# A change to a kernel

A Trainium2 kernel in raw Bass. Each change is traced through the code before it is run; then its result is given, and at the end why.

## The inputs

The reference program's inputs, by name, type and shape:

~~~text
x: float32 [6250, 128]
src: int32 [200000]
dst: int32 [200000]
edge_type_200: int32 [200000]
L0_gnn_emb_rel: float32 [200, 128]
L0_gnn_loop_weight: float32 [128, 128]
L0_gnn_attn_fc_w: float32 [128, 384]
L0_gnn_attn_fc2_w: float32 [1, 128]
L1_gnn_rel_embed: float32 [200, 128]
L1_gnn_W_r1: float32 [128, 128]
L1_gnn_W_sl1: float32 [128, 128]
L1_gnn_W_el1: float32 [128, 128]
L1_gnn_W_r2: float32 [128, 128]
L1_gnn_W_sl2: float32 [128, 128]
L1_gnn_W_el2: float32 [128, 128]
~~~

## The kernel

This version passes the check below. Parts that the changes do not touch are left out, as marked.

~~~python
from contextlib import ExitStack, contextmanager
import concourse.bass as bass
from concourse import mybir
F32 = mybir.dt.float32
BF16 = mybir.dt.bfloat16
I32 = mybir.dt.int32
I16 = mybir.dt.int16
ALU = mybir.AluOpType
ACT = mybir.ActivationFunctionType
AX = mybir.AxisListType.X
P = 128
N, D, R, E = 6250, 128, 200, 200000
R2 = R - P
TN = 125
NT = N // TN
# ... lines 16 to 20 left out
EP = 125
# ... lines 22 to 25 left out
G = 5
KG = N // G
TG = TN // G
GC = 2
GW = GC * P // GRAN
# ... lines 31 to 33 left out
HI = NT
CW = G * HI
GROUPS = (4, 4, 4, 4, 3, 3, 3)
JB = max(GROUPS)
BT = len(GROUPS)
GROUP_AT = [sum(GROUPS[:j_]) for j_ in range(BT)]
BCH = JB * GC
HGR = 32
NHG = KGP // HGR
HNODES = HGR * G
# ... lines 44 to 55 left out
NBK = 2
RD = 4
HS = HI + 2
HH = HS // 2
RD_WORDS = HH * TN
ND3 = 3 * D
# ... lines 62 to 72 left out
GT = 4
GSIZES = (4,) * 11 + (2,) * 3
GAT = [sum(GSIZES[:g_]) for g_ in range(len(GSIZES) + 1)]
NGR = len(GSIZES)
# ... lines 77 to 83 stand in the diff
    for k_ in range(3 if t_ >= THIRD else 2):
        best = None
        for g_ in range(NGR - 1):
            w_ = GSIZES[g_]
            n_ = min(SLENS[k_] * GT // w_, t_ + (1, 1 if t_ >= THIRD else 2, 2)[k_] - DONE_U[g_])
            if GAT[g_ + 1] + (k_ == 0) <= t_ and n_ * w_ >= 2 * GT and STRETCH.get((t_, k_ - 1), (NGR,))[0] != g_ \
                    and (best is None or n_ * w_ > best[0] * GSIZES[best[1]]):
                best = (n_, g_)
        if best is None:
            break
        n_, g_ = best
        STRETCH[t_, k_] = (g_, DONE_U[g_], DONE_U[g_] + n_)
        DONE_U[g_] += n_
STRETCHES = list(STRETCH)
HELD, HELD_AT, HELD_TO = [], {}, {}
for key_ in STRETCHES:
    g_, u_, e_ = STRETCH[key_]
    nu_ = NU * GT // GSIZES[g_]
    for i_ in range(-(-(e_ - u_) // nu_)):
        HELD_AT[key_ + (i_,)] = len(HELD)
        HELD.append((key_, g_, u_ + i_ * nu_, min(u_ + i_ * nu_ + nu_, e_)))
    HELD_TO[key_] = len(HELD)
def tiles_of(g):
    return range(GAT[g], GAT[g + 1])
PIECES, GROUP_TO = [], []
for g_ in range(NGR):
    each_ = RD_WORDS // (TN * len(tiles_of(g_)))
    for u_ in range(DONE_U[g_], HS, each_):
        PIECES.append((0, g_, u_, min(u_ + each_, HS)))
    GROUP_TO.append(len(PIECES))
LOWER = len(PIECES)
for t_ in range(NT):
# ... lines 116 to 121 stand in the diff
SEQ["types", 0] = len(SEQ)
SEQ["turned", 0] = len(SEQ)
for t_ in range(NT):
    if t_ + 1 < NT:
        for k_ in range(QK):
            SEQ["dr", t_ + 1, k_] = len(SEQ)
    if t_ == 0:
        SEQ["types", 1] = len(SEQ)
        SEQ["turned", 1] = len(SEQ)
        for b_ in range(NGB):
            SEQ["idx", b_] = len(SEQ)
# ... lines 133 to 143 stand in the diff
    def __init__(self, eng, sem, passed):
        self.passed = passed
        self.eng, self.sem, self.base, self.count = eng, sem, 0, 0
    def link(self, ins):
# ... lines 148 to 154 left out
    def turns(self, turn, each, turns):
# ... lines 156 to 158 left out
        assert self.count == each, (self.count, each)
        self.base, self.count = outer + turns * each, 0
def build(nc, x, src, dst, etype, emb_rel, loop_w, fc_w, fc2_w, rel_emb, W_r, W_sl, W_el, out):
    ctx = ExitStack()
    with ctx:
# ... lines 164 to 167 left out
        def dram(name, shape, dt):
            return nc.dram_tensor(name, shape, dt, kind="Internal").ap()
# ... lines 170 to 173 left out
        counts = dram("counts", (NT, P, HS * TN), BF16)
# ... lines 175 to 179 left out
        arena = sb("arena", [P, AW])
        at_ = [0]
        def here(word):
            at_[0] = word
        def carve(shape, dt=F32):
            n = 1
            for d_ in shape[1:]:
                n *= d_
            size = n
            n = n if dt in (F32, I32) else -(-n // 2)
            v_ = arena[:, at_[0]:at_[0] + n]
            at_[0] += n
            assert at_[0] <= AW, at_[0]
            if dt != F32:
                v_ = v_.bitcast(dt)[:, 0:size]
            names = "abcd"[:len(shape) - 1]
            if len(names) > 1:
                v_ = v_.rearrange("p (%s) -> p %s" % (" ".join(names), " ".join(names)), **dict(zip(names[1:], shape[2:])))
            return v_
        hs0 = carve([P, NT, ND3], BF16)
        acc = carve([P, NT, D])
        ROWS_AT = at_[0]
        rows = carve([P, 2, C, HW])
        TOH_AT = at_[0]
        toh = carve([P, C, R], BF16)
        HOTB_AT = at_[0]
        here(TOH_AT)
        hot = carve([P, HOTS, TN])
        assert at_[0] <= HOTB_AT
        here(HOTB_AT)
        hotb = carve([P, C, P], BF16)
        LIST_AT = at_[0]
# ... lines 212 to 215 left out
        AT_AT = at_[0]
        AT = carve([P, HI, TN], BF16)
        OHM_AT = at_[0]
        ohm = carve([P, 2, BCH, CW], BF16)
        ohl = carve([P, 2, BCH, P], BF16)
        ctb = carve([P, 2, 2, TN], BF16)
# ... lines 222 to 227 stand in the diff
        wfc = carve([P, ND3])
        embr = carve([P, 2, D])
        relr = carve([P, 2, D])
        relT = carve([P, R])
        assert at_[0] <= 9600
        here(9600)
# ... lines 234 to 238 left out
        vb = carve([P, ND3])
        IDX_AT = 16000 - 2 * KGP
        SRC_AT = at_[0]
        srcl = carve([P, EW], I32)
        REC_AT = at_[0]
# ... lines 244 to 246 left out
        assert at_[0] <= 16000
        here(REC_AT)
        recs = carve([P, NS, 2 * GRAN])
        assert at_[0] <= REC_AT + 3200
        here(IDX_AT)
        idx = carve([P, KGP, 2 * GC], BF16)
        here(AT_AT)
        qf = carve([P, EW])
        here(1536)
        recw = carve([P, NGB, GW, 2 * GRAN])
        recc = carve([P, 2, 2, GW * GRAN])
        assert at_[0] <= 8200
        here(LIST_AT)
        xin = carve([P, NT, D])
        assert at_[0] <= AT_AT
        here(HOTB_AT)
        viol = carve([P, EW])
        here(TOH_AT)
        prod = carve([P, XP, D])
        assert at_[0] <= HOTB_AT
        here(AT_AT)
# ... lines 268 to 274 left out
        here(OHM_AT)
        ohh = carve([P, NS, NHG], BF16)
        olt = carve([P, NS, HGR + 2], BF16)
        here(ROWS_AT)
        hs1 = carve([P, NT, ND3], BF16)
        hs = [hs0, hs1]
        here(HOTB_AT)
# ... lines 282 to 284 left out
        assert at_[0] <= LIST_AT
        here(LIST_AT)
        ring = carve([P, RD, RD_WORDS], BF16)
        assert at_[0] <= AT_AT
# ... lines 289 to 299 left out
        idx2 = sb("idx2", [P, 2, 2, TG * GC * 2], BF16)
# ... lines 301 to 340 left out
        wall = sb("wall", [P, 2, ND3])
        wlp = sb("wlp", [P, D + 2])
        relW = sb("relW", [P, 2, 2, ND3], BF16)
# ... lines 344 to 354 left out
        pair = [ctx.enter_context(nc.psum_tensor(f"pair{i}", [P, 1024], F32)) for i in range(NBK)]
# ... lines 356 to 362 left out
        S = {}
        spare = ("u_done th_ready th_ps cf_ready cf_ps z_ready w_ready wm acc_c fin pb ev oh hotT_ready hot_ready ct_done cte at_stored "
# ... lines 365 to 367 left out
        def s(name):
            if name not in S:
                S[name] = s(spare.pop()) if name.startswith("g_") else sem(name)
            return S[name]
        def seq(*key):
            return SEQ[key]
# ... lines 374 to 381 left out
        def groups_of(n, w):
            two = pair[n % NBK]
            if w == 4:
                return two[:, :].rearrange("p (b f) -> p b f", b=2)[:, :, 0:2 * CW].rearrange("p b (d h) -> p h b d", h=HI)
            return two[:, 0:2 * CW].rearrange("p (d h) -> p h d", h=HI), two[:, 512:512 + CW].rearrange("p (d h) -> p h d", h=HI)
# ... lines 387 to 389 left out
        def sp_shared(sp):
# ... lines 391 to 407 left out
            sp.dma_start(tst[0:1, 0, 0:NT + 1], starts[0:KG + 1:TG].rearrange("(a t) -> a t", a=1),
# ... lines 409 to 425 left out
        def sp_fast(sp):
# ... lines 427 to 438 left out
            def load_wide(t, first):
                if t >= 1:
                    sp.wait_ge(s("pb"), seq("dr", t - 1, QK - 1) + 1)
                for a, w in ((d16, dB), (e16, eB)):
                    sp.dma_start(w[:], a[bass.ds(first, WIN)].partition_broadcast(P)).then_inc(s("ld_wide"), 16)
            def reshape_terms(t):
                sp.wait_ge(s("ev"), seq("dr", t, QK - 1) + 1)
                for b in range(QB):
                    sp.dma_start(drs[t % 2, :, b * QK * QW:(b + 1) * QK * QW], drow[GRAN * b:GRAN * b + 3].rearrange("p k w -> p (k w)"))\
                        .then_inc(s("dr_stored"), 16)
                sp.wait_ge(s("dr_stored"), 16 * QB * (t + 1))
                if t >= 1:
# ... lines 451 to 462 stand in the diff
            def load_held(t, k, i):
                if (t, k, i) not in HELD_AT:
                    return
                n = HELD_AT[t, k, i]
                key, g, u0, u1 = HELD[n]
# ... lines 468 to 480 stand in the diff
                             counts[tiles[0]:tiles[-1] + 1, :, u0 * TN:u1 * TN].rearrange("t p f -> p t f"))\
                    .then_inc(s("ring%d" % (m % RD)), 16)
            f1 = window(1)
            load_sources(1, f1)
# ... lines 485 to 496 left out
            for t in range(NT):
# ... lines 498 to 511 left out
                if t < NT - 1:
                    store_x1(t)
                load_held(t, 1, 2)
                load_held(t, 2, 0)
# ... lines 516 to 521 stand in the diff
        def pool_shared(pool):
            pool.iota(iota_i[:], [[1, 256]], base=0, channel_multiplier=0).then_inc(s("iotas"), 1)
            pool.iota(thr_i[:], [[TN, NT + 1]], base=0, channel_multiplier=0).then_inc(s("iotas"), 1)
            pool.iota(kcol_i[:], [[CW * GB, NGB]], base=0, channel_multiplier=CW).then_inc(s("iotas"), 1)
# ... lines 526 to 558 left out
        def act_shared(act):
# ... lines 560 to 562 left out
            for d_, s_ in ((relr[0:P, 0, :], rel_emb[0:P]), (relr[0:R2, 1, :], rel_emb[P:R]),
                           (wall[:, 0, 0:D], W_el[0]), (wall[:, 0, D:2 * D], W_sl[0]), (wall[:, 0, 2 * D:ND3], W_r[0]),
                           (wall[:, 1, 0:D], W_el[1]), (wall[:, 1, D:2 * D], W_sl[1]), (wall[:, 1, 2 * D:ND3], W_r[1])):
                act.dma_start(d_, s_).then_inc(s("ld_wgt"), 16)
            act.wait_ge(s("ld_dst"), 48)
            act.activation(d16s[0:EP], dall[0:EP], ACT.Copy, bias=SHIFT).then_inc(s("d16_ready"), 1)
            for k in range(NXP):
                act.wait_ge(s("ld_x%d" % k), 32)
                act.activation(xs[0:EP, k * XP:(k + 1) * XP, 0:D], xin[0:EP, k * XP:(k + 1) * XP, :], ACT.Copy).then_inc(s("xs_copied"), 1)
            act.wait_ge(s("ld_et"), 32)
            act.activation(e16s[0:EP], etl[0:EP], ACT.Copy, bias=SHIFT).then_inc(s("e16_ready"), 1)
        def act_evac(act, n, o, i):
            act.wait_ge(s("pb"), n + 1)
            act.activation(o, i, ACT.Copy).then_inc(s("ev"), 1)
        def act_fast(act):
            def terms(t):
                if t >= 1:
                    act.wait_ge(s("dr_stored"), 16 * QB * t)
                for k in range(QK):
                    n = seq("dr", t, k)
                    act_evac(act, n, drow[0:99, k, :], slot(n)[0:99, 0:QW])
            def types_in(t):
                n = seq("types", t)
                act_evac(act, n, ctd[0:TN, :], slot(n)[0:TN, 0:R])
            def types(t):
                n = seq("turned", t)
# ... lines 589 to 610 stand in the diff
            def roots(t):
                act.wait_ge(s("var"), t + 1)
                act.activation(nv[0:TN, 1, :], nv[0:TN, 0, :], ACT.Sqrt).then_inc(s("rs1"), 1)
            def node_t(t):
                n = seq("node", t)
                act.wait_ge(s("hT"), t + 1)
                act.activation(nT[:, 1, 0:TN], slot(n)[:, 0:TN], ACT.Copy).then_inc(s("hTc"), 1)
            def node_a(k, t):
# ... lines 619 to 624 stand in the diff
                    act.activation(hs1[0:TN, t, 0:D], b_[0:TN, 2 * D:ND3], ACT.Copy, scale=norm[0:TN, t:t + 1]).then_inc(s("h0"), 1)
                if n >= 2:
                    act.wait_ge(s("res_set"), n - 1)
                w = rstd if k == 0 else niso
                act.activation(slt[0:TN, n % 2, :], b_[0:TN, D:2 * D], ACT.Copy, scale=w[0:TN, t:t + 1]).then_inc(s("h0"), 1)
            def node_b(k, t):
                n = k * NT + t
                act.wait_ge(s("r1"), n + 1)
                act.activation(hs[k][0:TN, t, D:2 * D], tmp[0:TN, n % 2, :], ACT.Copy).then_inc(s("h1"), 1)
            def own_turned(t):
                n = seq("node", t)
                act.wait_ge(s("pb"), n + 1)
                act.activation(acc[:, t, 0:TN], slot(n)[:, P:P + TN], ACT.Copy).then_inc(s("ev"), 1)
# ... lines 638 to 645 left out
            act.activation(relT[:], bank[2][:, 0:R], ACT.Copy).then_inc(s("relT_c"), 1)
# ... lines 647 to 650 left out
            for t in range(NT):
# ... lines 652 to 659 left out
                for c in range(C):
# ... lines 661 to 664 left out
                    r = act.activation(hot[:, c % HOTS, :], hotb[:, c, 0:TN], ACT.Copy, scale=wexp[:, c:c + 1])
# ... lines 666 to 669 left out
                if t == 0:
# ... lines 671 to 673 left out
                    for b in range(NGB):
                        n = seq("idx", b)
                        act_evac(act, n, idx[:, b * GB:(b + 1) * GB, :], slot(n)[:, :].rearrange("p (m g) -> p g m", g=GB))
                    for j in range(BT):
                        batch(0, j)
                    node_t(0)
                    node_a(0, 0)
                elif t == NT - 1:
# ... lines 682 to 686 left out
                    for j in range(BT):
                        batch(t, j)
                else:
                    for j in range(3):
                        batch(t, j)
                    roots(t)
                    if t + 1 < NT:
                        types_in(t + 1)
                    batch(t, 3)
                    if t + 1 < NT:
# ... lines 697 to 702 stand in the diff
                if t < NT:
                    node_a(1, t)
                if t >= 1:
                    node_b(1, t - 1)
# ... lines 707 to 719 left out
        def pe_shared(pe):
            pe.wait_ge(s("ld_att"), 16 * 5)
            pe.matmul(bank[0][:, 0:ND3], w2[:, 0:1].broadcast_to([P, P]), wfc[:], start=True, stop=True).then_inc(s("vb_ps"), 1)
# ... lines 723 to 732 left out
        def pe_fast(pe):
# ... lines 734 to 743 left out
            def before(n):
                if n >= NBK:
                    pe.wait_ge(s("ev"), n - NBK + 1)
                return slot(n)
            def terms(t):
                pe.wait_ge(s("hotT_ready"), t + 1)
                for k in range(QK):
                    n = seq("dr", t, k)
# ... lines 752 to 758 left out
                    r.then_inc(s("pb"), 1)
            def types_in(t):
                n = seq("types", t)
# ... lines 762 to 765 left out
                r.then_inc(s("pb"), 1)
            def types(t):
                n = seq("turned", t)
                b_ = before(n)
                pe.wait_ge(s("ev"), seq("types", t) + 1)
                pe.matmul(b_[:, 0:TN], ctd[0:TN, 0:P], identb[0:TN, 0:TN], start=True, stop=True)
                pe.matmul(b_[0:R2, P:P + TN], ctd[0:TN, P:R], identb[0:TN, 0:TN], start=True, stop=True).then_inc(s("pb"), 1)
            def degree(t):
                pe.wait_ge(s("ev"), seq("turned", t) + 1)
                o = sums[0:TN, D + 2:D + 3]
# ... lines 776 to 783 stand in the diff
                    for c in range(GC):
                        r = pe.matmul(group_of(n, gi), ohl[:, sl, gi * GC + c, :], ohm[:, sl, gi * GC + c, :],
                                      start=(c == 0), stop=(c == GC - 1))
                r.then_inc(s("pb"), 1)
            def unit(o, moving, u, start, stop):
                for j in range(3):
                    js = slice(j * D, (j + 1) * D)
                    if u < 2:
                        n_ = (P, R2)[u]
                        w = relW[0:n_, 0, u, js]
                    else:
                        n_ = TN
# ... lines 796 to 819 stand in the diff
                pe.transpose(b_[:, 0:TN], yr[0:TN, t % 2, :], ident[0:TN, 0:TN]).then_inc(s("hT"), 1)
            def x1_node(t):
                pe.wait_ge(s("hTc"), t + 1)
                pe.matmul(half(seq("node", t))[0:TN, 0:ND3], nT[:, 1, 0:TN], wall[:, 0, :], start=True, stop=True).then_inc(s("nm"), 1)
            def own_turned(t):
                pe.wait_ge(s("res_set"), t + 1)
                pe.transpose(slot(seq("node", t))[:, P:P + TN], agg2[0:TN, t % 2, :], ident[0:TN, 0:TN]).then_inc(s("pb"), 1)
# ... lines 827 to 831 left out
            for k in range(2):
                pe.matmul(bank[4 + k][:, 0:D], relT[:, 0:P], wall[:, k, 2 * D:ND3], start=True, stop=True)
                pe.matmul(bank[4 + k][0:R2, D:2 * D], relT[:, P:R], wall[:, k, 2 * D:ND3], start=True, stop=True).then_inc(s("relW_ps"), 1)
            pe.wait_ge(s("relW_used"), 1)
            terms(0)
            types_in(0)
            types(0)
            for t in range(NT):
# ... lines 840 to 846 stand in the diff
                if t + 1 < NT:
# ... lines 848 to 858 stand in the diff
                degree(t)
                for c in range(C):
                    if c % WMG == 0:
                        pe.wait_ge(s("wm"), NWM * t + c // WMG + 1)
# ... lines 863 to 867 left out
                stretch(t, 0, 1)
                if t == 0:
                    types_in(1)
                    types(1)
                    for b in range(NGB):
                        n = seq("idx", b)
                        pe.wait_ge(s("recc_ready"), b + 1)
                        b_ = before(n)
                        for m in range(2 * GC):
                            r = pe.transpose(b_[:, m * P:(m + 1) * P], recc[:, b % 2, m // GC, (m % GC) * P:(m % GC + 1) * P], ident[:])
                        r.then_inc(s("pb"), 1)
                    for j in range(BT):
                        batch(0, j)
                    x1_in(0)
                    x1_node(0)
                elif t == NT - 1:
                    x1_in(t)
                    stretch(t, 0, 2)
                    x1_node(t)
                    for i in range(3):
                        stretch(t, 1, i)
                    own_turned(t)
                    for j in range(BT):
                        batch(t, j)
                        if j < 3:
                            stretch(t, 2, j)
                else:
                    batch(t, 0)
                    stretch(t, 0, 2)
                    for j in range(1, 3):
                        batch(t, j)
                    if t + 1 < NT:
                        types_in(t + 1)
                    batch(t, 3)
                    if t + 1 < NT:
                        types(t + 1)
                    stretch(t, 1, 0)
                    batch(t, 4)
                    if (t, 2) in STRETCH:
                        stretch(t, 1, 1)
                    batch(t, 5)
# ... lines 909 to 914 stand in the diff
                    else:
                        stretch(t, 1, 1)
                    x1_node(t)
                    if (t, 2) in STRETCH:
                        stretch(t, 2, 1)
                    else:
                        stretch(t, 1, 2)
            def node_m(t):
                n = NT + t
                g = GROUP_OF[t]
                if t == GAT[g]:
# ... lines 926 to 929 left out
                pe.matmul(node_bank(t)[0:TN, 0:ND3], hb[:, g % 2, (t - GAT[g]) * TN:(t - GAT[g] + 1) * TN], wall[:, 1, :], start=True, stop=True)\
# ... lines 931 to 934 left out
            for m in range(LOWER):
                k, g, u0, u1 = PIECES[m]
                w = len(tiles_of(g))
                o = per_tile(bank[(1, 6)[g % 2]][:, 0:w * TN], w)
                if u0 == DONE_U[g] and g >= 2:
                    pe.wait_ge(s("sum_read"), g - 1)
                pe.wait_ge(s("ring%d" % (m % RD)), 16 * (m // RD + 1))
                part = ring[:, m % RD, 0:w * (u1 - u0) * TN].rearrange("p (t u d) -> p t u d", t=w, d=TN)
                for u in range(u0, u1):
                    if u == HS - 1 and g == 0:
                        pe.wait_ge(s("hs_ready"), NT)
                    r = unit(o, part[:, :, u - u0, :], u, u == DONE_U[g], u == HS - 1)
                    if u >= DONE_U[g] + 2 and owed and u < u1 - 1:
                        node_m(owed.pop(0))
                r.then_inc(s("piece_done"), 1)
                if u1 == HS:
                    if g == 0:
                        pe.wait_ge(s("ev"), len(SEQ))
# ... lines 953 to 955 left out
            AMID = {6 + 4 * j_: t_ for j_, t_ in enumerate(tiles_of(NGR - 1))}
            for m in range(LOWER, len(PIECES)):
                k, t, u0, u1 = PIECES[m]
                o = bank[4 + t % 2][0:TN, 0:ND3]
                if u0 == 0 and t >= 2:
                    pe.wait_ge(s("sum_read"), NGR + t - 1)
                pe.wait_ge(s("ring%d" % (m % RD)), 16 * (m // RD + 1))
                part = ring[:, m % RD, 0:(u1 - u0) * TN].rearrange("p (u d) -> p u d", d=TN)
                for u in range(u0, u1):
# ... lines 965 to 968 left out
                    if u < 2:
                        n_ = (P, R2)[u]
                        r = pe.matmul(o, part[0:n_, u, :], relW[0:n_, 1, u, :], start=(u == 0), stop=False)
                    else:
                        r = pe.matmul(o, part[0:TN, u - u0, :], hs1[0:TN, u - 2, :], start=False, stop=(u == HS - 1))
                r.then_inc(s("piece_done"), 1)
        def dve_shared(v, link):
# ... lines 976 to 997 left out
            v.tensor_scalar(thr5[:], iota_i[:, 0:HGR + 2], float(G), None, ALU.mult)
# ... lines 999 to 1024 left out
            link(v.tensor_copy(vb[:], bank[0][:, 0:ND3]))
# ... lines 1026 to 1063 left out
        def dve_fast(v, link):
            def first_scores():
                v.wait_ge(s("gath_x"), 16 * C)
                for c0, c1 in ((0, XP), (XP, C)):
                    w = c1 - c0
                    link(v.tensor_tensor(prod[:, 0:w, :], rows[:, 0, c0:c1, 0:D], vb[:, None, 0:D].broadcast_to([P, w, D]), ALU.mult))
                    link(v.tensor_reduce(rows[:, 0, c0:c1, D], prod[:, 0:w, :], AX, ALU.add))
            first_scores()
            for k in range(2):
                v.wait_ge(s("relW_ps"), k + 1)
                for h, n_ in ((0, P), (1, R2)):
                    w = bank[4 + k][0:n_, h * D:(h + 1) * D]
                    parts = [relW[0:n_, k, h, j * D:(j + 1) * D] for j in range(3)]
                    link(v.tensor_copy(parts[0], w))
                    link(v.tensor_tensor(tmp[0:n_, h, :], w, parts[0], ALU.subtract))
                    link(v.tensor_copy(parts[1], tmp[0:n_, h, :]))
                    link(v.tensor_tensor(parts[2], tmp[0:n_, h, :], parts[1], ALU.subtract))
# ... lines 1081 to 1083 left out
            def split(col, parts, n_):
                link(v.tensor_copy(parts[:, 0:1], col))
                link(v.tensor_tensor(dpart[0:n_, 0:1], col, parts[:, 0:1], ALU.subtract))
                link(v.tensor_copy(parts[:, 1:2], dpart[0:n_, 0:1]))
                return v.tensor_tensor(parts[:, 2:3], dpart[0:n_, 0:1], parts[:, 1:2], ALU.subtract)
            for h, n_ in ((0, P), (1, R2)):
                link(v.tensor_tensor(tmp[0:n_, h, :], embr[0:n_, h, :], vb[0:n_, 2 * D:ND3], ALU.mult))
                link(v.tensor_reduce(dpart[0:n_, 1:2], tmp[0:n_, h, :], AX, ALU.add))
                link(split(dpart[0:n_, 1:2], Zr[0:n_, h, 0:3], n_))
            def matches(out_, list_, two):
                shape = [P, WIN // 2, 2]
                return v.tensor_tensor(out_.rearrange("p (j t) -> p j t", t=2), list_.rearrange("p (j t) -> p j t", t=2),
                                       two[:, None, :].broadcast_to(shape), ALU.is_equal)
# ... lines 1097 to 1112 left out
            def paired(hot_, col2, n_):
                w = hot_.shape[-1]
                shape = [P, n_, w // 2, 2]
                return v.tensor_tensor(hot_.rearrange("p c (j t) -> p c j t", t=2),
# ... lines 1117 to 1125 stand in the diff
                v.tensor_copy(et2[:], etw[:, q, :][:, :, None].broadcast_to([P, C, 2]))
                link(v.tensor_scalar(dstB[:], dstw[:, q, :], -BIG, None, ALU.mult))
                if t >= 1:
                    v.wait_ge(s("wm"), NWM * t)
# ... lines 1130 to 1136 stand in the diff
                link(v.tensor_scalar(LS[:], dstB[:], dstB[:, C - 1:C], -1.0, ALU.subtract, ALU.mult))
            def terms(t):
                v.wait_ge(s("ld_dr"), 16 * (t + 1))
                link(v.tensor_tensor(dr[:], drw[:, 0, :], drw[:, 1, :], ALU.add))
                v.tensor_tensor(dr[:], dr[:], drw[:, 2, :], ALU.add).then_inc(s("dr_summed"), 1)
            def weights(t):
                q = t % 2
                if t >= 1:
                    stretch_sum(t - 1, 2 if (t - 1, 2) in STRETCH else 1)
# ... lines 1146 to 1192 left out
            def node_in(k, t):
                n = k * NT + t
                b_ = half(seq("node", t)) if k == 0 else node_bank(t)
# ... lines 1196 to 1198 left out
                if k == 0 and t >= 2:
                    v.wait_ge(s("pb"), seq("node", t - 2) + 1)
# ... lines 1201 to 1204 left out
                r_, hi = b_[0:TN, 2 * D:ND3], hs[k][0:TN, t, 0:D]
# ... lines 1206 to 1209 left out
            def node_out(k, t):
                n = k * NT + t
                v.wait_ge(s("h1"), n + 1)
                v.tensor_tensor(hs[k][0:TN, t, 2 * D:ND3], tmp[0:TN, n % 2, :], hs[k][0:TN, t, D:2 * D], ALU.subtract)\
                    .then_inc(s("hs_ready"), 1)
            def stretch_sum(t, k):
                if (t, k) not in STRETCH:
                    return
                g = STRETCH[t, k][0]
                m = STRETCHES.index((t, k))
                v.wait_ge(s("held_done"), HELD_TO[t, k])
                w = GSIZES[g]
                v.wait_ge(s("ev"), seq("node", GAT[g + 1] - 1) + 1)
                if m >= 1:
                    v.wait_ge(s("st_read"), m)
# ... lines 1225 to 1241 stand in the diff
                v.wait_ge(s("ld_src"), 32)
                a, i_ = qf[0:EP], srcl[0:EP]
                link(v.tensor_scalar(a, i_, 1.0 / TN, -0.496, ALU.mult, ALU.add))
                link(v.tensor_scalar(a, a, TO_WHOLE, TO_WHOLE, ALU.add, ALU.subtract))
                v.scalar_tensor_tensor(recs[0:EP, :, GRAN:2 * GRAN], a.rearrange("p (j r) -> p j r", r=GRAN), -float(TN),
                                       i_.rearrange("p (j r) -> p j r", r=GRAN), ALU.mult, ALU.add)
                v.scalar_tensor_tensor(recs[0:EP, :, 0:GRAN], dall[0:EP].rearrange("p (j r) -> p j r", r=GRAN), float(HI),
# ... lines 1249 to 1251 left out
            prepare_edges(0)
            records()
            terms(0)
            for t in range(NT):
                more = t + 1 < NT
                weights(t)
                if more:
                    prepare_wide(t + 1)
                if t == 0:
                    finalize(0)
                    prepare_edges(1)
                    for b in range(NGB):
                        v.wait_ge(s("ld_rec%d" % b), 16)
                        if b >= 2:
                            v.wait_ge(s("pb"), seq("idx", b - 2) + 1)
# ... lines 1267 to 1271 left out
                    v.wait_ge(s("ev"), seq("idx", NGB - 1) + 1)
                    for j in range(BT):
                        batch(0, j)
                    normalise(0)
                elif t == NT - 1:
                    finalize(t)
                    normalise(t)
                    batch(t, 0)
                    stretch_sum(t, 0)
                    node_in(0, t)
                    batch(t, 1)
                    node_out(0, t)
                    stretch_sum(t, 1)
                    for j in range(2, BT):
                        batch(t, j)
# ... lines 1287 to 1301 stand in the diff
                    terms(t + 1)
            stretch_sum(NT - 1, 2)
            v.wait_ge(s("st_read"), len(STRETCHES))
            def finish(g):
# ... lines 1306 to 1308 left out
                v.wait_ge(s("ev"), seq("node", tiles_of(g)[-1]) + 1)
                if g >= 2:
                    v.wait_ge(s("nm"), NT + GAT[g - 1])
                v.tensor_tensor(per_tile(o, w), per_tile(bank[(1, 6)[g % 2]][:, 0:w * TN], w), acc[:, GAT[g]:GAT[g + 1], 0:TN], ALU.add)\
# ... lines 1313 to 1324 left out
            def layer_sum(t, o):
                b_, n_ = bank[4 + t % 2], norm[0:TN, t:t + 1]
                v.wait_ge(s("piece_done"), LOWER + 2 * t + 2)
                link(v.scalar_tensor_tensor(o, b_[0:TN, 0:D], n_, acc[0:TN, t, :], ALU.mult, ALU.add))
                link(v.scalar_tensor_tensor(o, b_[0:TN, D:2 * D], n_, o, ALU.mult, ALU.add))
                v.scalar_tensor_tensor(o, b_[0:TN, 2 * D:ND3], n_, o, ALU.mult, ALU.add).then_inc(s("sum_read"), 1)
# ... lines 1331 to 1351 left out
        here(0)
# ... lines 1353 to 1373 left out
        g_wfc = carve([P, ND3])
# ... lines 1375 to 1386 left out
        def g_tile(t_, i):
            return t_[:, bass.ds(i, 1), :].rearrange("p a f -> p (a f)")
        def sp_general(sp):
# ... lines 1390 to 1405 left out
            def lists(b, *pairs):
                for a, w in pairs:
# ... lines 1408 to 1441 left out
        def act_general(act):
            def nodes(k):
                with act.Fori(0, NT) as i:
                    act.wait_ge(s("g_tp%d" % k), i + 1)
                    act.activation(nT[:, 0, :], bank[0][:, 0:P], ACT.Copy).then_inc(s("g_xt%d" % k), 1)
            nodes(0)
            with act.Fori(0, NT) as i:
                act.wait_ge(s("g_ct"), 1)
                act.sem_clear(s("g_ct"))
                act.activation(g_cT[:, 0, :], bank[5][:, 0:P], ACT.Copy)
                act.activation(g_cT[0:R2, 1, :], bank[5][0:R2, P:2 * P], ACT.Copy).then_inc(s("g_ctc"), 1)
                act.wait_ge(s("g_er"), 1)
                act.sem_clear(s("g_er"))
                act.activation(g_erT[:, bass.ds(i * TN, TN)], bank[5][:, 2 * P:2 * P + TN], ACT.Copy).then_inc(s("g_ed"), 1)
            with act.Fori(0, NBMAX) as b:
                with act.Fori(0, NT) as i:
                    for g in range(NTG):
# ... lines 1459 to 1462 left out
                        act.activation(g_hotT[:, g * TGRP:g * TGRP + w, :],
                                       bank[g % 2][:, :].bitcast(BF16)[:, 0:w * P].rearrange("p (c e) -> p c e", e=P), ACT.Copy)\
# ... lines 1465 to 1470 left out
                    for c in range(C):
                        r = act.activation(g_hot[:, c, :], g_hotb[:, c, :], ACT.Copy, scale=wexp[:, c:c + 1])
# ... lines 1473 to 1480 left out
        def pe_general(pe):
# ... lines 1482 to 1546 left out
            for k in (1, 2):
# ... lines 1548 to 1555 left out
                with pe.Fori(0, NT) as i:
# ... lines 1557 to 1561 left out
                    pe.matmul(bank[6][0:TN, 0:D], g_sT[:, 0:TN], wall[:, k - 1, 2 * D:ND3], start=True, stop=True).then_inc(s("g_fo"), 1)
        def dve_general(v):
# ... lines 1564 to 1568 left out
            def turn_over(*names):
                for n_ in names:
                    v.sem_clear(s("g_" + n_))
# ... lines 1572 to 1575 left out
            for n_, c_ in (("ld_wgt", 128), ("ld_att", 80), ("ld_src", 32), ("st_l16", 64)):
                v.wait_ge(s(n_), c_)
# ... lines 1578 to 1622 left out
            with v.Fori(0, NT) as i:
                one = bass.ds(i, 1)
                link(v.memset(g_cacc[:], 0.0))
                turn_over()
                with v.Fori(0, NBMAX) as b:
# ... lines 1628 to 1630 left out
                    link(v.tensor_scalar(FS[:], dstw[:, 0, :], thr[:, one], None, ALU.subtract))
# ... lines 1632 to 1641 left out
                v.tensor_scalar(niso[:, one], fin[:, 1:2], 0.0, None, ALU.is_gt)
                v.tensor_scalar(iso[:, one], fin[:, 1:2], 0.0, None, ALU.is_equal)
                link(v.tensor_scalar(degs[:, one], fin[:, 1:2], 1.0, None, ALU.max))
# ... lines 1645 to 1651 left out
            with v.Fori(0, NBMAX) as b:
# ... lines 1653 to 1668 left out
                with v.Fori(0, NT) as i:
                    one = bass.ds(i, 1)
                    mrun, bt = g_mrun[:, one], g_ssd[:, one, 1:2].rearrange("p a f -> p (a f)")
                    acc = g_acc[:, one, 0:D + 2].rearrange("p a f -> p (a f)")
                    link(v.tensor_scalar(FS[:], dstw[:, 0, :], thr[:, one], None, ALU.subtract))
# ... lines 1674 to 1714 left out
            with v.Fori(0, NT) as i:
                one = bass.ds(i, 1)
                a = lambda f0, f1: g_acc[:, one, f0:f1].rearrange("p a f -> p (a f)")
                link(v.tensor_tensor(fin[:, 3:4], a(D + 1, D + 2), iso[:, one], ALU.add))
                link(v.reciprocal(fin[:, 4:5], fin[:, 3:4]))
                link(v.tensor_tensor(fin[:, 4:5], fin[:, 4:5], niso[:, one], ALU.mult))
                link(v.scalar_tensor_tensor(g_agg[:], a(0, D), fin[:, 4:5], g_tile(g_res, i), ALU.mult, ALU.add))
                link(v.scalar_tensor_tensor(g_agg[:], g_xs[:, one, 0:D].rearrange("p a f -> p (a f)"), iso[:, one], g_agg[:], ALU.mult, ALU.add))
# ... lines 1723 to 1728 left out
            def layer_norm(k):
# ... lines 1730 to 1734 left out
                with v.Fori(0, NT) as i:
                    one = bass.ds(i, 1)
                    a = g_acc[0:TN, one, 0:D].rearrange("p a f -> p (a f)")
                    v.tensor_scalar(a, a, mv[0:TN, one, 0:1].rearrange("p a f -> p (a f)"), rstd[0:TN, one],
# ... lines 1739 to 1741 left out
            for k in (1, 2):
                with v.Fori(0, NT) as i:
                    one = bass.ds(i, 1)
                    v.tensor_copy(slt[:, 0, :], g_acc[:, one, 0:D].rearrange("p a f -> p (a f)")).then_inc(s("g_sg%d" % k), 1)
                    v.wait_ge(s("g_mp%d" % k), i + 1)
                    link(v.tensor_scalar(tmp[:, 0, :], bank[1][:, D:2 * D], niso[:, one], None, ALU.mult))
                    link(v.scalar_tensor_tensor(g_tile(g_res, i), bank[1][:, 0:D], iso[:, one], tmp[:, 0, :], ALU.mult, ALU.add))
# ... lines 1749 to 1753 left out
                with v.Fori(0, NBMAX) as b:
# ... lines 1755 to 1759 left out
                    with v.Fori(0, NT) as i:
                        one = bass.ds(i, 1)
                        a = g_acc[:, one, 0:D].rearrange("p a f -> p (a f)")
                        link(v.tensor_scalar(FS[:], dstw[:, 0, :], thr[:, one], None, ALU.subtract))
# ... lines 1764 to 1771 left out
                with v.Fori(0, NT) as i:
                    one = bass.ds(i, 1)
                    if k == 2:
                        v.nop().then_inc(s("g_freex"), 1)
                    link(v.tensor_copy(g_agg[:], g_acc[:, one, 0:D].rearrange("p a f -> p (a f)")))
# ... lines 1777 to 1781 left out
                    o0, o1, yt = tmp[0:TN, 0, :], tmp[0:TN, 1, :], g_acc[0:TN, one, 0:D].rearrange("p a f -> p (a f)")
                    link(v.scalar_tensor_tensor(o0, bank[6][0:TN, 0:D], norm[0:TN, one], g_res[0:TN, one, :].rearrange("p a f -> p (a f)"),
# ... lines 1784 to 1786 left out
                    else:
# ... lines 1788 to 1794 left out
                        link(v.tensor_copy(mv[0:TN, one, :].rearrange("p a f -> p (a f)"), fin[0:TN, 6:8]))
# ... lines 1796 to 1855 left out
def kernel(**inputs):
# ... lines 1857 to 1862 left out
    for name in _INS:
        v = _np.ascontiguousarray(inputs[name])
        arrays[f"in_{name}_dram"] = v
        a[name] = nc.dram_tensor(f"in_{name}_dram", v.shape, _mybir.dt.from_np(v.dtype), kind="ExternalInput").ap()
    out = nc.dram_tensor("out_0_dram", (N, D), F32, kind="ExternalOutput").ap()
# ... lines 1868 to 1873 left out
~~~

## The check

Each version is built for the chip and then run in the instruction-level simulator with its race detector on. The run must end, and the outputs must be finite and agree with the reference within bounds. A version can fail by a data race, a semaphore race, a deadlock, NaN or inf, wrong values, a read of memory that it has not written, or a refusal by the build. The simulator fills memory that was never written with NaN and refuses most reads of bytes that still belong to an earlier tile.

## Change 1, to the kernel above

~~~diff
--- before.py
+++ after.py
@@ -77,7 +77,7 @@
 GROUP_OF = [g_ for g_ in range(NGR) for _ in range(GSIZES[g_])]
 HOTS = 26
 NU = 4
-THIRD = 30
+THIRD = 44
 SLENS = (3 * NU, 3 * NU, 2 * NU)
 STRETCH, DONE_U = {}, [0] * NGR
 for t_ in range(6, NT):
@@ -116,6 +116,19 @@
     PIECES += [(1, t_, 0, HH), (1, t_, HH, HS)]
 assert EP * EW == E and NS * GRAN == EW and NT * TN == N and KG * G == N and TG * G == TN and sum(GROUPS) == TG and JB <= 4
 assert QB * QK * QW == WIN and QW % C == 0 and CW <= 256 and NXP * XP == NT and NBMAX * WIN <= E + PAD
+MAIN = 44
+FREE_FROM = 33
+AHEAD, ORDER, BN = {}, [], {}
+for i_ in range(NT - MAIN):
+    for j_ in range(BT):
+        AHEAD.setdefault(9 + 4 * i_ + j_ // 2, []).append((MAIN + i_, j_))
+for t_ in range(NT):
+    ORDER += [(t_, j_) for j_ in range(BT) if t_ < MAIN] + AHEAD.get(t_, [])
+for n_, key_ in enumerate(ORDER):
+    BN[key_] = n_
+assert max(AHEAD) < FREE_FROM
+def stored(n):
+    return 32 * min(n, MAIN) + 16 * max(n - MAIN, 0)
 SEQ = {}
 for k_ in range(QK):
     SEQ["dr", 0, k_] = len(SEQ)
@@ -133,11 +146,14 @@
     if t_ == NT - 1:
         SEQ["node", t_] = len(SEQ)
     for j_ in range(BT):
-        SEQ["cnt", t_, j_] = len(SEQ)
+        if t_ < MAIN:
+            SEQ["cnt", t_, j_] = len(SEQ)
         if 1 <= t_ < NT - 1 and j_ == 2:
             SEQ["types", t_ + 1] = len(SEQ)
         if 1 <= t_ < NT - 1 and j_ == 3:
             SEQ["turned", t_ + 1] = len(SEQ)
+    for key_ in AHEAD.get(t_, []):
+        SEQ[("cnt",) + key_] = len(SEQ)
     if t_ < NT - 1:
         SEQ["node", t_] = len(SEQ)
 class Chain:
@@ -222,6 +238,10 @@
         yr = carve([P, 2, D])
         held = carve([P, 2, GT * NU * TN], BF16)
         hotT, tohT1 = dB.bitcast(BF16), eB.bitcast(BF16)
+        here(FREE_FROM * ND3 // 2)
+        AT2 = carve([P, HI, TN], BF16)
+        idx_ahead = carve([P, 2, TG * GC * 2], BF16)
+        assert at_[0] <= NT * ND3 // 2
         here(0)
         xs = carve([P, NT, HW])
         dall = carve([P, EW], I32)
@@ -451,12 +471,15 @@
                     sp.wait_ge(s("dr_summed"), t)
                 sp.dma_start(drw[:], drs[t % 2].rearrange("j (p c) -> p j c", c=C)).then_inc(s("ld_dr"), 16)
             def store_counts(t):
-                sp.wait_ge(s("ev"), seq("cnt", t, BT - 1) + 1)
-                if t + 2 < NT:
+                if t < MAIN:
+                    sp.wait_ge(s("ev"), seq("cnt", t, BT - 1) + 1)
                     sp.wait_ge(s("wm"), NWM * (t + 1) + 1)
-                sp.dma_start(counts[t][:, 2 * TN:HS * TN], AT[:, :, :].rearrange("p h d -> p (h d)")).then_inc(s("at_stored"), 16)
+                    sp.dma_start(counts[t][:, 2 * TN:HS * TN], AT[:, :, :].rearrange("p h d -> p (h d)")).then_inc(s("at_stored"), 16)
                 sp.wait_ge(s("ev"), seq("turned", t) + 1)
                 sp.dma_start(counts[t][:, 0:2 * TN], ctb[:, t % 2, :, :].rearrange("p h d -> p (h d)")).then_inc(s("at_stored"), 16)
+            def store_ahead(ct):
+                sp.wait_ge(s("ev"), seq("cnt", ct, BT - 1) + 1)
+                sp.dma_start(counts[ct][:, 2 * TN:HS * TN], AT2[:, :, :].rearrange("p h d -> p (h d)")).then_inc(s("at2_stored"), 16)
             def store_x1(t):
                 sp.wait_ge(s("x1_ready"), t + 1)
                 sp.dma_start(x1d[t * TN:(t + 1) * TN], yr[0:TN, t % 2, :]).then_inc(s("x1_stored"), 16)
@@ -468,13 +491,17 @@
                 if n >= 2:
                     sp.wait_ge(s("held_done"), n - 1)
                 w = GSIZES[g]
-                sp.wait_ge(s("at_stored"), 32 * GAT[g + 1])
+                sp.wait_ge(s("at_stored"), stored(GAT[g + 1]))
+                if GAT[g + 1] > MAIN:
+                    sp.wait_ge(s("at2_stored"), 16 * (NT - MAIN))
                 sp.dma_start(held[:, n % 2, 0:w * (u1 - u0) * TN].rearrange("p (t f) -> p t f", t=w),
                              counts[GAT[g]:GAT[g + 1], :, u0 * TN:u1 * TN].rearrange("t p f -> p t f")).then_inc(s("held%d" % (n % 2)), 16)
             def load_piece(m):
                 k, j, u0, u1 = PIECES[m]
                 tiles = tiles_of(j) if k == 0 else range(j, j + 1)
-                sp.wait_ge(s("at_stored"), 32 * (tiles[-1] + 1))
+                sp.wait_ge(s("at_stored"), stored(tiles[-1] + 1))
+                if tiles[-1] >= MAIN:
+                    sp.wait_ge(s("at2_stored"), 16 * (NT - MAIN))
                 if m >= RD:
                     sp.wait_ge(s("piece_done"), m - RD + 1)
                 sp.dma_start(ring[:, m % RD, 0:len(tiles) * (u1 - u0) * TN].rearrange("p (t f) -> p t f", t=len(tiles)),
@@ -516,6 +543,9 @@
                 load_held(t, 2, 1)
                 load_held(t + 1, 0, 0)
                 store_counts(t)
+                for ct, j in AHEAD.get(t, []):
+                    if j == BT - 1:
+                        store_ahead(ct)
             store_x1(NT - 1)
             for m in range(RD, len(PIECES)):
                 load_piece(m)
@@ -589,22 +619,27 @@
                 b_ = slot(n)
                 act.wait_ge(s("pb"), n + 1)
                 if t >= 2:
-                    act.wait_ge(s("at_stored"), 32 * (t - 1))
+                    act.wait_ge(s("at_stored"), stored(t - 1))
                     act.wait_ge(s("acc_c"), NAC * (t - 1))
                 act.activation(ctb[:, t % 2, 0, :], b_[:, 0:TN], ACT.Copy)
                 act.activation(ctb[0:R2, t % 2, 1, :], b_[0:R2, P:P + TN], ACT.Copy).then_inc(s("ev"), 1)
             def batch(t, j):
-                if j == 0 and t >= 1:
+                if (t, j) not in BN:
+                    return
+                if j == 0 and 1 <= t < MAIN:
                     act.wait_ge(s("at_stored"), 32 * t)
+                if j == 0 and t > MAIN:
+                    act.wait_ge(s("at2_stored"), 16 * (t - MAIN))
+                o = AT if t < MAIN else AT2
                 n = seq("cnt", t, j)
                 d0, w = GROUP_AT[j] * G, GROUPS[j]
                 if w == 4:
-                    act_evac(act, n, AT[:, :, d0:d0 + w * G].rearrange("p h (b d) -> p h b d", b=2), groups_of(n, w))
+                    act_evac(act, n, o[:, :, d0:d0 + w * G].rearrange("p h (b d) -> p h b d", b=2), groups_of(n, w))
                 else:
                     two, one = groups_of(n, w)
                     act.wait_ge(s("pb"), n + 1)
-                    act.activation(AT[:, :, d0:d0 + 2 * G], two, ACT.Copy)
-                    act.activation(AT[:, :, d0 + 2 * G:d0 + 3 * G], one, ACT.Copy).then_inc(s("ev"), 1)
+                    act.activation(o[:, :, d0:d0 + 2 * G], two, ACT.Copy)
+                    act.activation(o[:, :, d0 + 2 * G:d0 + 3 * G], one, ACT.Copy).then_inc(s("ev"), 1)
             def self_in(t):
                 act.wait_ge(s("xT"), t + 1)
                 act.activation(nT[:, 0, 0:TN], bank[1][:, 0:TN], ACT.Copy).then_inc(s("xTc"), 1)
@@ -619,6 +654,8 @@
                 n = k * NT + t
                 b_ = half(seq("node", t)) if k == 0 else node_bank(t)
                 act.wait_ge(s("nm"), n + 1)
+                if k == 0 and t == FREE_FROM:
+                    act.wait_ge(s("at2_stored"), 16 * (NT - MAIN))
                 if k == 0:
                     act.activation(hs0[0:TN, t, 0:D], b_[0:TN, 2 * D:ND3], ACT.Copy).then_inc(s("h0"), 1)
                 else:
@@ -697,6 +734,8 @@
                         types(t + 1)
                     for j in range(4, BT):
                         batch(t, j)
+                    for key in AHEAD.get(t, []):
+                        batch(*key)
                     node_t(t)
                     node_a(0, t)
             for t in range(NT + 1):
@@ -776,8 +815,10 @@
                 pe.matmul(o, ctb[:, t % 2, 0, :], onesb[:, 0:1], start=True, stop=False)
                 pe.matmul(o, ctb[0:R2, t % 2, 1, :], onesb[0:R2, 0:1], start=False, stop=True)
             def batch(t, j):
-                pe.wait_ge(s("oh"), BT * t + j + 1)
-                sl = (BT * t + j) % 2
+                if (t, j) not in BN:
+                    return
+                pe.wait_ge(s("oh"), BN[t, j] + 1)
+                sl = BN[t, j] % 2
                 n = seq("cnt", t, j)
                 before(n)
                 for gi in range(GROUPS[j]):
@@ -796,24 +837,22 @@
                         w = hs0[0:TN, u - 2, js]
                     r = pe.matmul(o, w, moving[0:n_], start=start and j == 0, stop=stop and j == 2)
                 return r
-            def stretch(t, k, i, a=0, b=None):
+            def stretch(t, k, i):
                 if (t, k, i) not in HELD_AT:
                     return
                 n = HELD_AT[t, k, i]
                 key, g, u0, u1 = HELD[n]
                 m = STRETCHES.index(key)
-                v0, v1 = min(u0 + a, u1), u1 if b is None else min(u0 + b, u1)
-                if i == 0 and a == 0 and m >= 1:
+                if i == 0 and m >= 1:
                     pe.wait_ge(s("st_read"), m)
                 if u1 > 2:
                     pe.wait_ge(s("hs_ready"), u1 - 2)
                 pe.wait_ge(s("held%d" % (n % 2)), 16 * (n // 2 + 1))
                 w = GSIZES[g]
                 part = held[:, n % 2, 0:w * (u1 - u0) * TN].rearrange("p (t u d) -> p t u d", t=w, d=TN)
-                for u in range(v0, v1):
+                for u in range(u0, u1):
                     r = unit(per_tile(bank[6][:, 0:w * TN], w), part[:, :, u - u0, :], u, u == STRETCH[key][1], u == STRETCH[key][2] - 1)
-                if v0 < v1 == u1:
-                    r.then_inc(s("held_done"), 1)
+                r.then_inc(s("held_done"), 1)
             def x1_in(t):
                 pe.wait_ge(s("x1_ready"), t + 1)
                 b_ = before(seq("node", t))
@@ -840,7 +879,6 @@
                 q = t % 2
                 if t + 1 < NT:
                     self_in(t + 1)
-                stretch(t, 0, 0, 0, 1)
                 pe.wait_ge(s("th_ready"), t + 1)
                 pe.matmul(bank[0][0:1, 0:P], lf[:, C - 1:C], ident[:], start=True, stop=True)
                 pe.matmul(bank[0][0:1, P:2 * P], lm_in[:, 0:1], ident[:], start=True, stop=True).then_inc(s("th_ps"), 1)
@@ -848,11 +886,10 @@
                     self_out(t + 1)
                 if t >= 1:
                     own_turned(t - 1)
-                stretch(t, 0, 0, 1, 2)
                 pe.wait_ge(s("cf_ready"), t + 1)
                 pe.matmul(bank[0][:, 2 * P:2 * P + 1], cfb[0:1, 0, :], ones[0:1, 0:1], start=True, stop=True)
                 pe.matmul(bank[0][:, 2 * P + 1:2 * P + 2], cfb[0:1, 1, :], ones[0:1, 0:1], start=True, stop=True).then_inc(s("cf_ps"), 1)
-                stretch(t, 0, 0, 2)
+                stretch(t, 0, 0)
                 if t >= 1:
                     pe.wait_ge(s("fin"), t)
                 pe.wait_ge(s("wm"), NWM * t + 1)
@@ -909,6 +946,8 @@
                     if (t, 2) in STRETCH:
                         stretch(t, 1, 2)
                     batch(t, 6)
+                    for key in AHEAD.get(t, []):
+                        batch(*key)
                     x1_in(t)
                     if (t, 2) in STRETCH:
                         stretch(t, 2, 0)
@@ -1117,9 +1156,6 @@
                                        iotap[:, 0:w].rearrange("p (j t) -> p j t", t=2)[:, None, :, :].broadcast_to(shape),
                                        col2[:, :, None, :].broadcast_to(shape), ALU.is_equal)
             def prepare_edges(t):
-                edge_nodes(t)
-                edge_types(t)
-            def edge_nodes(t):
                 q = t % 2
                 v.wait_ge(s("ld_w%d" % q), 32 * (t // 2 + 1))
                 v.tensor_scalar(dl2[:], dstw[:, q, :][:, :, None].broadcast_to([P, C, 2]), thr[:, t:t + 1], None, ALU.subtract)
@@ -1130,7 +1166,6 @@
                     v.wait_ge(s("acc_c"), NAC * t)
                     v.wait_ge(s("pb"), seq("types", t - 1) + 1)
                 paired(hotb, dl2, C)
-            def edge_types(t):
                 paired(toh, et2, C).then_inc(s("hot_ready"), 1)
                 v.tensor_tensor(Kx[:, 1:C], dstB[:, 1:C], dstB[:, 0:C - 1], ALU.subtract)
                 v.tensor_scalar(FS[:], dstB[:], dstB[:, 0:1], None, ALU.subtract)
@@ -1225,17 +1260,20 @@
                 a = acc[:, GAT[g]:GAT[g + 1], 0:TN]
                 v.tensor_tensor(a, per_tile(bank[6][:, 0:w * TN], w), a, ALU.add).then_inc(s("st_read"), 1)
             def batch(t, j):
-                n = BT * t + j
+                if (t, j) not in BN:
+                    return
+                n = BN[t, j]
+                pairs = idx2[:, t % 2] if t < MAIN else idx_ahead
                 if j == 0:
                     for kind in range(2):
-                        r = v.tensor_copy(idx2[:, t % 2, kind, :].rearrange("p (g c t) -> p g c t", c=GC, t=2),
+                        r = v.tensor_copy(pairs[:, kind, :].rearrange("p (g c t) -> p g c t", c=GC, t=2),
                                           idx[:, t * TG:(t + 1) * TG, kind * GC:(kind + 1) * GC][:, :, :, None].broadcast_to([P, TG, GC, 2]))
                     link(r)
                 if n >= 2:
-                    v.wait_ge(s("pb"), seq("cnt", (n - 2) // BT, (n - 2) % BT) + 1)
+                    v.wait_ge(s("pb"), seq("cnt", *ORDER[n - 2]) + 1)
                 c0, n_ = GROUP_AT[j] * GC * 2, GROUPS[j] * GC
                 for kind, o in ((0, ohm), (1, ohl)):
-                    r = paired(o[:, n % 2, 0:n_, :], idx2[:, t % 2, kind, c0:c0 + n_ * 2].rearrange("p (c t) -> p c t", t=2), n_)
+                    r = paired(o[:, n % 2, 0:n_, :], pairs[:, kind, c0:c0 + n_ * 2].rearrange("p (c t) -> p c t", t=2), n_)
                 r.then_inc(s("oh"), 1)
             def records():
                 v.wait_ge(s("st_l16"), 64)
@@ -1287,15 +1325,17 @@
                 else:
                     for j in range(2):
                         batch(t, j)
-                    edge_nodes(t + 1)
+                    if more:
+                        prepare_edges(t + 1)
+                    stretch_sum(t, 0)
                     batch(t, 2)
-                    edge_types(t + 1)
-                    stretch_sum(t, 0)
                     finalize(t)
                     batch(t, 3)
                     normalise(t)
                     for j in range(4, BT):
                         batch(t, j)
+                    for key in AHEAD.get(t, []):
+                        batch(*key)
                     if (t, 2) in STRETCH:
                         stretch_sum(t, 1)
                 if more:
~~~

### Trace

1. The diff, hunk by hunk.
   - `THIRD` 30 to 44: alters the `STRETCH`, `HELD` and `PIECES` tables.
   - New `MAIN`, `FREE_FROM`, `AHEAD`, `ORDER`, `BN` and `stored(n)`.
   - `SEQ`: `cnt` of tiles 44..49 moves into earlier iterations.
   - `AT2` and `idx_ahead` are carved inside `hs0`.
   - SP: `store_counts` keeps only the `ctb` store for t >= 44. New `store_ahead` uses semaphore `at2_stored`. `load_held` and `load_piece` get new thresholds.
   - ACT: `types`, `batch` and `node_a` waits; ahead batches.
   - PE: `batch` by `BN`; `stretch` loses its split.
   - DVE: `prepare_edges` is merged again, `stretch_sum(t, 0)` moves before batch 2, and `batch` uses `BN` and `idx_ahead`.

2. `AHEAD` by hand. i_=0 gives 9:(44,0),(44,1); 10:(44,2),(44,3); 11:(44,4),(44,5); 12:(44,6). i_=5 gives 29..32, so `max(AHEAD)` is 32, below 33. `ORDER` appends the main batches of t and then the ahead ones, and DVE, PE and ACT all issue in that order. `SEQ` places the ahead entries after `cnt t,6` and before `node t`, and PE runs them before `x1_in(t)`. The slot order agrees.

3. Space. `hs0` is 50*384/2 = 9600 words. `AT2` starts at 33*192 = 6336 and takes 3125 words, to 9461. `idx_ahead` takes 2*100/2 = 100 words, to 9561. The assert holds.

4. Does another user of words 6336..9561 collide? `recw` and `recc` lie within 1536..8200 and serve only the `idx` work of t=0; `evac` through `ev` ends it long before t=9. `hs0` tiles 0..32 end at word 6336. Tile 33 is first written by `node_a(0, 33)`, after `at2_stored` >= 96. The sixth `store_ahead` is issued in SP iteration 32, behind `wm` of iteration 33, which precedes `node_a(0, 33)`. There is no cycle. DVE's writes into tile 33 follow `h1`, so they follow that wait. Closed.

5. `idx_ahead` has a single buffer. Tile 45 overwrites it at t=13, after (44,6) at t=12. Between them DVE waited on `pb` for `ORDER[n - 2]` entries past (44,6), and PE's `pb` for (44,6) follows its `oh`. The copy is linked before `paired` reads it. All of `idx` is filled at t=0, so tile 44's columns exist at t=9.

6. `AT2` reuse. ACT `batch(45, 0)` waits `at2_stored` 16, raised by the store of 44 in SP iteration 12. Only one such DMA is ever in flight, so 16*(t-MAIN) has one meaning.

7. DVE reorder. `stretch_sum(t, 0)` now stands before batch 2 and needs PE's `stretch(t, 0, 0..2)`. PE places the last of these after `batch(t, 0)`, for which DVE has already raised `oh`. The `hs_ready` value needed for k=0 is at most t-1. PE waits `st_read` at `stretch(t, 1, 0)`, after batch 3. No cycle. `prepare_edges` keeps its waits on `acc_c`, `wm` and `pb` before batch 2, where `edge_nodes` had them.

8. `THIRD`. For 30 <= t < 44 the two-stretch schedule is used. Every branch tests `(t, 2) in STRETCH`, and `load_held` skips missing keys. For t >= 44 the three-way branch is followed. `PIECES` starts from `DONE_U[g_]` and is regenerated consistently.

9. Totals of `at_stored`. Tiles 0..43 give 32 each and tiles 44..49 give 16, so the end value is 1408+96 = 1504 = `stored(50)`. Held groups reaching past 44 also wait for all 96 of `at2_stored`. Contents are complete.

10. Is each `at_stored` threshold met by only one set of increments? For t < 44 yes: ACT `batch(t, 0)` waits 32*t before it evacuates, and SP stores tile t only after `ev` of `cnt t,6`. Tile t's stores therefore start only when all earlier ones have finished.

11. The same question for t >= 44. ACT `batch` returns at once, so its `at_stored` wait is gone. `store_counts(45)` waits only for `ev` of `turned 45`, raised in iteration 44. Before it, SP waits `store_x1(45)` on `x1_ready` 46, and the printed `load_held` calls. `x1_ready` 46 needs ACT `roots(45)`, which stands before `types_in(46)` and `types(46)`. `load_held` in iteration 45 may use groups up to `GAT[g+1]` <= 45, at most 44, so its threshold is at most `stored(44)` = 1408. No printed `at_stored` threshold makes SP wait for tile 44's store.

12. Does the held buffer pace SP behind ACT `types(46)`? `load_held(46, 0, 0)` waits `held_done` n-1, which reaches at most the second-last piece of t=45. PE runs that piece after `x1_in(45)` but before `x1_node(45)`, if it is `stretch(45, 2, 0)`. `x1_in` waits `ev` >= seq(node)-1, which covers `types 46` but not `turned 46`. `hTc`, which would cover it, is waited only in `x1_node`. The order is not supplied. `dr 46` is also earlier in `SEQ` than `turned 46`, so `reshape_terms(46)` does not supply it either.

13. So by the `at_stored` waits alone, at ACT `types(46)`, which waits `stored(45)` = 1424, two DMAs could be in flight: tile 44's `ctb` store (1408 to 1424) and tile 45's (towards 1440). The Trainium skill's DMA page says the engines post their +1 independently, that completion is not FIFO per issuing engine, and that two DMAs sharing one semaphore can meet a threshold with mixed increments. If they were, the wait could pass with tile 44's read of `ctb[:, 0]` unfinished while ACT overwrites it for tile 46. The former code stored 45 only after `cnt 45,6`, which followed `types(46)` on ACT. That guard left with the moved batches.

14. Other thresholds of this kind: `types(45)` waits 1408 with tile 44's store possibly issued, unless a held load for the group ending at 44 waited first; this depends on the table. `types(48)` waits 1456 in the same manner. By time, tile 44's small store should finish long before, so values would probably stay right; only an ordering check would object.

15. Weighing. Placement, deadlock, index and total checks close. The remaining fault is the ambiguous `at_stored` wait for tiles >= 44. It does not depend on data, but on whether the detector holds DMAs of one queue to be unordered. The forecast is a semaphore race, with a pass possible if the detector takes one queue's completions in order; some SP lines of the loop are left out.

Verdict before the run: it fails with a semaphore race (chance of passing: 40 in 100).

### Result

The version failed with a data race.

~~~text
RaceCondition: Single-core race (core 0)
READ(arena) without proper synchronization with prior op WRITE(arena) which is DVE instruction #3419, but this READ is only synchronized with DVE instructions through #3416.
Prior Instruction I-37284 : DVE TensorTensor wait:S[pb]>=154 out=[dt.bfloat16@arena_set+81282:[[93856, 128], [1, 2000]]] in=[dt.bfloat16@bank7_set+768:[[1024, 128], [0, 8], [1, 250]], dt.bfloat16@arena_set+18922:[[93856, 128], [2, 8], [0, 125], [1, 2]]] op=AluOpType.is_equal 
Current Instruction I-25647 :  PE Matmult wait:S[ev]>=154 out=[dt.float32@pair1_set:[[1024, 128], [1, 250]]] in=[dt.bfloat16@arena_set+81282:[[93856, 128], [1, 250]], dt.bfloat16@arena_set+85282:[[93856, 128], [1, 128]]] start_tensor_calc=True stop_tensor_calc=False tile_size=(128, 128) tile_position=(0, 0) 
~~~

## Trying a fix

The DVE write at offset 81282 takes its indices from 18922 = 2 * 9461, the start of `idx_ahead`, so it is a batch of a tile from `MAIN` on. PE reads the same slot behind `ev` >= 154. The guard `if (t, j) not in BN` never returns: `ORDER` also holds the keys of `AHEAD`, so `BN` has tiles 44 to 49 too. Iterations 44 to 49 therefore run those batches again. PE's wait `oh` >= `BN[t, j] + 1` was met long before, and does not cover DVE #3419. A repair must separate the ahead call from the tile's own loop, on DVE, PE and ACT alike; raising the count would keep the duplicates, which also overwrite `hs0`. Separately, step 13's `at_stored` count may stand behind this fault; if so, each late `ctb` store must wait for all earlier stores.

~~~diff
--- before.py
+++ after.py
@@ -476,4 +476,6 @@
                     sp.wait_ge(s("wm"), NWM * (t + 1) + 1)
                     sp.dma_start(counts[t][:, 2 * TN:HS * TN], AT[:, :, :].rearrange("p h d -> p (h d)")).then_inc(s("at_stored"), 16)
+                if t >= MAIN:
+                    sp.wait_ge(s("at_stored"), stored(t))
                 sp.wait_ge(s("ev"), seq("turned", t) + 1)
                 sp.dma_start(counts[t][:, 0:2 * TN], ctb[:, t % 2, :, :].rearrange("p h d -> p (h d)")).then_inc(s("at_stored"), 16)
@@ -624,6 +626,6 @@
                 act.activation(ctb[:, t % 2, 0, :], b_[:, 0:TN], ACT.Copy)
                 act.activation(ctb[0:R2, t % 2, 1, :], b_[0:R2, P:P + TN], ACT.Copy).then_inc(s("ev"), 1)
-            def batch(t, j):
-                if (t, j) not in BN:
+            def batch(t, j, ahead=False):
+                if (t >= MAIN) != ahead:
                     return
                 if j == 0 and 1 <= t < MAIN:
@@ -736,5 +738,5 @@
                         batch(t, j)
                     for key in AHEAD.get(t, []):
-                        batch(*key)
+                        batch(*key, True)
                     node_t(t)
                     node_a(0, t)
@@ -815,6 +817,6 @@
                 pe.matmul(o, ctb[:, t % 2, 0, :], onesb[:, 0:1], start=True, stop=False)
                 pe.matmul(o, ctb[0:R2, t % 2, 1, :], onesb[0:R2, 0:1], start=False, stop=True)
-            def batch(t, j):
-                if (t, j) not in BN:
+            def batch(t, j, ahead=False):
+                if (t >= MAIN) != ahead:
                     return
                 pe.wait_ge(s("oh"), BN[t, j] + 1)
@@ -948,5 +950,5 @@
                     batch(t, 6)
                     for key in AHEAD.get(t, []):
-                        batch(*key)
+                        batch(*key, True)
                     x1_in(t)
                     if (t, 2) in STRETCH:
@@ -1260,6 +1262,6 @@
                 a = acc[:, GAT[g]:GAT[g + 1], 0:TN]
                 v.tensor_tensor(a, per_tile(bank[6][:, 0:w * TN], w), a, ALU.add).then_inc(s("st_read"), 1)
-            def batch(t, j):
-                if (t, j) not in BN:
+            def batch(t, j, ahead=False):
+                if (t >= MAIN) != ahead:
                     return
                 n = BN[t, j]
@@ -1336,5 +1338,5 @@
                         batch(t, j)
                     for key in AHEAD.get(t, []):
-                        batch(*key)
+                        batch(*key, True)
                     if (t, 2) in STRETCH:
                         stretch_sum(t, 1)
~~~

Each batch now runs once per engine, so `oh`, `pb` and `ev` advance as `BN` and `SEQ` count them. From tile 44 on, a `ctb` store starts only after `stored(t)`, so its increments follow those any lower threshold counts; SP waits there only for DMAs it has already issued, which cannot deadlock. The remaining risk is an ordering that the removed late batches or the former `cnt` wait in `store_counts` supplied to left-out lines. A pass is somewhat more likely than not. Chance of passing: 66 in 100.

The patched version passed the check.

The pass confirms that the repeated batches were the fault, and the `ahead` guard cures it with the early schedule kept; the patched version was not run on a chip. The cause's "each late `ctb` store must wait for all earlier stores" is not proven: no run flagged `at_stored` or tested that hunk alone. Its wait adds order whose need was not shown: from tile 44 on, a `ctb` store cannot start before the earlier counted stores have finished.

## Why change 1 failed

The rule comes from the code and the message: a count already met orders nothing for a second execution. Before the change each batch ran once, in the order of `BT * t + j`, so each wait on `oh` asked for a new count. A chip would be harmed by the code's own layout: ACT's repeat writes `AT2` over live `hs0` tiles, and extra increments release later waits early (not run).

The trace in hindsight. Step 2 listed the contents of `ORDER` and concluded that the engines "all issue in that order", without testing the guard against them. Step 11 then stated "ACT `batch` returns at once". Both assume that `(t, j) not in BN` is true for t >= 44. Evaluating `(44, 0) in BN`, whose entry is 70, and then reading `for j in range(BT): batch(t, j)` in the last iteration and `batch(t, 0)` in the middle branch would have shown the second execution.

Step 4 closed the `hs0` overlap, and steps 5 and 6 the reuse of `idx_ahead` and `AT2`, for early runs only; the repeats write all three places again. Step 15 then called the `at_stored` wait the remaining fault, which does not hold with the repeats unseen.

The `at_stored` ambiguity of steps 11 to 13 is not this failure. The patched version adds a wait there together with the guard, so its pass does not show whether that wait was needed. The Trainium skill's DMA page says completion is not FIFO per issuing engine, but whether two such stores are ever in flight together was not shown.

To carry over. When work is moved to an earlier iteration and the old call sites stay, evaluate the skip condition with a moved key on every engine. Membership in a table that also lists the moved keys cannot by itself serve as that condition.
